# A change to a kernel

A Trainium2 kernel in raw Bass. Each change is traced through the code before it is run; then its result is given, and at the end why.

## The inputs

The reference program's inputs, by name, type and shape:

~~~text
x: float32 [32, 256, 256]
adj: float32 [256, 256]
L0_gnn_w3_w: float32 [256, 512]
L0_gnn_w3_b: float32 [256]
L0_gnn_u3_w: float32 [256, 256]
L0_gnn_u3_b: float32 [256]
L0_gnn_w4_w: float32 [256, 512]
L0_gnn_w4_b: float32 [256]
L0_gnn_w5_w: float32 [256, 512]
L0_gnn_w5_b: float32 [256]
L0_gnn_u5_w: float32 [256, 256]
L0_gnn_u5_b: float32 [256]
L1_gnn_Wq: float32 [256, 256]
L1_gnn_Wk: float32 [256, 256]
L1_gnn_Wv: float32 [256, 256]
L2_gnn_weight: float32 [256, 256]
L2_gnn_bias: float32 [256]
L3_gnn_weight: float32 [256, 256]
L3_gnn_bias: float32 [256]
~~~

## The kernel

This version passes the check below. Parts that the changes do not touch are left out, as marked.

~~~python
from contextlib import ExitStack
import concourse.bass as bass
from concourse import mybir
P = 128
F32 = mybir.dt.float32
F32R = mybir.dt.float32r
ALU = mybir.AluOpType
ACT = mybir.ActivationFunctionType
AX = mybir.AxisListType
EPS = 1e-5
TINY = 1.1754944e-38
class Split:
    def __init__(self, hi, lo):
        self.hi, self.lo = hi, lo
class State:
    def __init__(self, sb, sem, name, full, by_graph):
        self.feat = sb(f"{name}_feat", full)
        self.feat_hi, self.feat_lo = sb(f"{name}_feat_hi", full, F32R), sb(f"{name}_feat_lo", full, F32R)
        self.node_hi, self.node_lo = sb(f"{name}_node_hi", by_graph, F32R), sb(f"{name}_node_lo", by_graph, F32R)
        self.s_feat = sem(f"{name}_s_feat")
        self.s_feat_hi, self.s_feat_lo = sem(f"{name}_s_feat_hi"), sem(f"{name}_s_feat_lo")
        self.s_turned = sem(f"{name}_s_turned")
        self.s_blocks, self.s_moved = sem(f"{name}_s_blocks"), sem(f"{name}_s_moved")
        self.s_node_hi, self.s_node_lo = sem(f"{name}_s_node_hi"), sem(f"{name}_s_node_lo")
# ... lines 25 to 27 left out
        self.ps0, self.ps1 = psum(f"{name}_ps0", full), psum(f"{name}_ps1", full)
# ... lines 29 to 49 left out
class Layers:
    def __init__(self, sb, sem, name, lane, per_graph, input_t, s_input_t, pair_before, sum_split, normed, result, v,
                 rel_split, sq_sum):
        self.ps0, self.ps1 = lane.ps0, lane.ps1
# ... lines 54 to 56 left out
        self.sum_t = lane.cand
        self.sum_hi, self.sum_lo = sum_split
        self.normed = normed
        self.result = result
        self.x_hi, self.x_lo = per_graph(lane.a_hi), per_graph(lane.a_lo)
        self.y_hi, self.y_lo = per_graph(lane.rh_hi), per_graph(lane.rh_lo)
        self.v_hi, self.v_lo = v
        self.rel, self.rel_sq = per_graph(lane.gate), per_graph(lane.z)
        self.rel_hi, self.rel_lo = rel_split
        self.sq_sum = sq_sum
        G, N = sq_sum.shape[1:]
        C = N // P
        self.stats = sb(name + "_stats", [P, G, C, 6])
        self.moments = sb(name + "_moments", [P, G, C, 2])
        self.pad = sb(name + "_pad", [P, G])
        self.var_eps = sb(name + "_var_eps", [P, G, C])
        self.rstd = sb(name + "_rstd", [P, G, C])
        self.inv_var = sb(name + "_inv_var", [P, G, C])
        self.std = sb(name + "_std", [P, G, C])
        self.norm_sq = sb(name + "_norm_sq", [P, G, C])
        self.norm_inv = sb(name + "_norm_inv", [P, G, C])
        self.s_residual = sem(name + "_layer_residual")
        self.s_sum_t = sem(name + "_layer_sum_t")
        self.s_sum_hi = sem(name + "_layer_sum_hi")
        self.s_sum_lo = sem(name + "_layer_sum_lo")
        self.s_sum_turned = sem(name + "_layer_sum_turned")
        self.s_inv_var = sem(name + "_layer_inv_var")
        self.s_std = sem(name + "_layer_std")
        self.s_sum = sem(name + "_layer_sum")
        self.s_stats = sem(name + "_layer_stats")
        self.s_moments = sem(name + "_layer_moments")
        self.s_var = sem(name + "_layer_var")
        self.s_rstd = sem(name + "_layer_rstd")
        self.s_normed = sem(name + "_layer_normed")
# ... lines 91 to 93 left out
        self.s_v = sem(name + "_layer_v")
        self.s_v_hi = sem(name + "_layer_v_hi")
        self.s_v_lo = sem(name + "_layer_v_lo")
        self.s_rel = sem(name + "_layer_rel")
        self.s_masked = sem(name + "_layer_masked")
# ... lines 99 to 113 left out
def build(nc, x, adj, w3_w, w3_b, u3_w, u3_b, w4_w, w4_b, w5_w, w5_b, u5_w, u5_b, wq, wk, wv,
          l2_w, l2_b, l3_w, l3_b, out):
    B, N, D = x.shape
    C = N // P
    G = 2
    T = G * N
    PAIRS = B // G
    assert N == D and C == 2 and T == 512
    LAST = PAIRS - 1
# ... lines 123 to 126 left out
    with ExitStack() as ctx:
        def sb(name, shape, dt=F32):
            return ctx.enter_context(nc.sbuf_tensor(name, shape, dt))
        def sem(name):
            return ctx.enter_context(nc.semaphore(name))
        def split_matrix(name):
            return Split(sb(name + "_hi", [P, C, D], F32R), sb(name + "_lo", [P, C, D], F32R))
# ... lines 134 to 145 left out
        adj_nat = sb("adj_nat", [P, C, N])
# ... lines 147 to 161 left out
        def psum(name, shape):
            return ctx.enter_context(nc.psum_tensor(name, shape, F32))
# ... lines 164 to 166 left out
        back = Lane(sb, psum, sem, "b", state_b, [P, C, T])
        def per_graph(t):
            return t[:].rearrange("p c (k n) -> p c k n", k=C)
        def quarters(t):
            return t[:].rearrange("p c (u n) -> p (c u) n", u=2)
        state_f.blocks, state_f.moved = quarters(front.gate), quarters(front.z)
# ... lines 173 to 177 left out
        def nodes(name, dt=F32):
            return sb(name, [P, G, C, D], dt)
        main = Layers(sb, sem, "b", back, per_graph, input_t, s_input_t, 0,
                      (sb("sum_hi", [P, C, T], F32R), sb("sum_lo", [P, C, T], F32R)), nodes("normed"), nodes("result"),
                      (nodes("v_hi", F32R), nodes("v_lo", F32R)), (nodes("rel_hi", F32R), nodes("rel_lo", F32R)),
                      sb("sq_sum", [P, G, N]))
        last_pair = Layers(sb, sem, "f", front, per_graph, x_front[:].rearrange("p g c d -> p g (c d)"), s_input_t, LAST,
                           (state_b.feat_hi, state_b.feat_lo), per_graph(state_f.feat), per_graph(front.gate),
                           (per_graph(state_f.feat_hi), per_graph(state_f.feat_lo)), (state_f.node_hi, state_f.node_lo),
                           front.cand[:, 0, :].rearrange("p (g n) -> p g n", g=G))
        w3_nat, w4_nat, w5_nat = back.gate[:], back.z[:], back.kept[:]
        flat = lambda t: t[:].rearrange("p g c d -> p (g c) d")
        halves = lambda t: (t[:, 0].rearrange("p (c d) -> p c d", c=C), t[:, 1].rearrange("p (c d) -> p c d", c=C))
        u3_nat, u5_nat = halves(back.cand)
# ... lines 192 to 195 left out
        s_stored = sem("s_stored")
# ... lines 197 to 202 left out
        def upto(n, k=1):
            return 2 * n + k + 1
        def ln(q, j, g):
            return 8 * q + 2 * j + g + 1
        def conv(q, j, g=1):
            return 4 * q + 2 * j + g + 1
        prepared = [adjT, u3T, w4T, w34T, w5T, u5T, wvT, wqk, norm_adjT]
        def prep_bank(i):
            ps = (back.ps0, back.ps1)[i // 2 % 2]
            return ps[:, i % 2, :].rearrange("p (c n) -> p c n", c=C)
        def later(n):
            return not (isinstance(n, int) and n == 0)
        block = ctx.enter_context(nc.Block())
        @block.sync
        def _(sp):
            def rows(w):
                return w.rearrange("(c p) d -> p c d", p=P)
# ... lines 220 to 225 left out
            sp.dma_start(u5_nat, rows(u5_w)).then_inc(s_load["u5"], 16)
            sp.dma_start(wv_nat, rows(wv)).then_inc(s_load["v"], 16)
            sp.dma_start(wq_nat, rows(wq)).then_inc(s_load["qk"], 16)
            sp.dma_start(wk_nat, rows(wk)).then_inc(s_load["qk"], 16)
            sp.dma_start(w2_nat, rows(l2_w)).then_inc(s_load["l23"], 16)
            sp.dma_start(w3s_nat, rows(l3_w)).then_inc(s_load["l23"], 16)
            def load_front(p):
                if not later(p - 1):
                    sp.wait_ge(s_in_turned, upto(0))
                sp.wait_ge(state_f.s_node_lo, upto(2 * p - 2))
                sp.dma_start(x_front[:], x_pairs[p]).then_inc(s_x_front, 16)
            def load_blocks(p):
                if later(p - 1):
                    sp.wait_ge(state_f.s_feat, upto(2 * p - 2))
                for b in range(4):
                    sp.dma_start(x_blocks[32 * b:32 * b + 32].rearrange("k c (r i) -> k c r i", i=32),
                                 x_turnable[p, b]).then_inc(s_x_blocks, 16)
            def keep_input(p):
                sp.wait_ge(state_f.s_feat, upto(2 * p))
                if later(p):
                    sp.wait_ge(main.s_residual, upto(p - 1))
                sp.dma_start(input_t[:], state_f.feat[:]).then_inc(s_input_t, 16)
            def keep_last_input():
                sp.wait_ge(state_f.s_feat, upto(2 * LAST))
                sp.wait_ge(state_f.s_node_lo, upto(2 * LAST))
                sp.dma_start(last_pair.input_t, state_f.feat[:]).then_inc(s_input_t, 16)
            def move_blocks(S, turn):
                sp.wait_ge(S.s_blocks, 2 * turn)
                for a in range(4):
                    for b in range(4):
                        sp.dma_start(S.moved[32 * a:32 * a + 32, b],
                                     S.blocks[32 * b:32 * b + 32, a]).then_inc(S.s_moved, 16)
            def store(Y, q):
                sp.wait_ge(Y.s_normed, ln(q, 3, 1))
                sp.dma_start(out_pairs[q + Y.pair_before], Y.result[:]).then_inc(s_stored, 16)
            load_front(1)
            load_blocks(1)
            keep_input(0)
            with sp.Fori(1, LAST) as p:
                load_front(p + 1)
                load_blocks(p + 1)
                keep_input(p)
                move_blocks(state_f, p)
                store(main, p - 1)
            keep_last_input()
            store(main, LAST - 1)
            store(last_pair, 0)
            sp.wait_ge(s_stored, 16 * PAIRS)
        @block.gpsimd
        def _(pool):
            pool.memset(ident[:], 0.0).then_inc(s_consts, 1)
            pool.memset(ones[:], 1.0).then_inc(s_consts, 1)
            pool.memset(neg_half[:], -0.5).then_inc(s_consts, 1)
            pool.memset(eps[:], EPS).then_inc(s_consts, 1)
            pool.wait_ge(s_consts, 4)
            pool.affine_select(out=ident[:], in_=ident[:], compare_op=ALU.not_equal, fill=1.0, base=0,
                               pattern=[[-1, P]], channel_multiplier=1).then_inc(s_consts, 1)
            def inverse_std(Y, q, j, g):
                pool.wait_ge(Y.s_moments, ln(q, j, g))
                pool.tensor_tensor(Y.var_eps[:, g], Y.moments[:, g, :, 1], eps[:], ALU.add).then_inc(Y.s_var, 1)
                pool.wait_ge(Y.s_var, ln(q, j, g))
                pool.tensor_tensor(Y.rstd[:, g], Y.var_eps[:, g], neg_half[:], ALU.pow).then_inc(Y.s_rstd, 1)
                if j == 0:
                    pool.wait_ge(Y.s_rstd, ln(q, 0, g))
                    pool.tensor_tensor(Y.inv_var[:, g], Y.rstd[:, g], Y.rstd[:, g], ALU.mult).then_inc(Y.s_inv_var, 1)
                    pool.tensor_tensor(Y.std[:, g], Y.var_eps[:, g], Y.rstd[:, g], ALU.mult).then_inc(Y.s_std, 1)
            def inverse_norm(Y, q, g):
                pool.wait_ge(Y.s_norm_sq, upto(q, g))
                pool.tensor_tensor(Y.norm_inv[:, g], Y.norm_sq[:, g], neg_half[:], ALU.pow).then_inc(Y.s_norm_inv, 1)
            def body(q):
                for k in range(2):
                    inverse_std(main, q, 0, k)
                for k in range(2):
                    inverse_norm(main, q, k)
                for k in range(2):
                    inverse_std(main, q, 1, k)
                for k in range(2):
                    inverse_std(main, q, 2, k)
                for k in range(2):
                    inverse_std(main, q, 3, k)
# ... lines 306 to 336 left out
        def _(pe):
            def product(bank, stationary, moving, start=True, stop=True):
                terms = [(s, m) for (sh, sl), (mh, ml) in zip(stationary, moving)
                         for s, m in ((sh, mh), (sh, ml), (sl, mh))]
                for i, (s, m) in enumerate(terms):
                    last = pe.matmul(bank, s, m, start=start and i == 0, stop=stop and i == len(terms) - 1,
                                     skip_group_check=True)
                return last
            def columns(m, k):
                return [(m.hi[:, c, k * P:(k + 1) * P], m.lo[:, c, k * P:(k + 1) * P]) for c in range(C)]
            def whole(m):
                return [(m.hi[:, c, :], m.lo[:, c, :]) for c in range(C)]
            def graph_columns(hi, lo, g, k):
                return [(hi[:, g, c, k * P:(k + 1) * P], lo[:, g, c, k * P:(k + 1) * P]) for c in range(C)]
            def graph_whole(hi, lo, g):
                return [(hi[:, g, c, :], lo[:, g, c, :]) for c in range(C)]
            def turn_matrix(i, src):
                bank = prep_bank(i)
                for k in range(C):
                    for c in range(C):
                        last = pe.transpose(bank[:, k, c * P:(c + 1) * P], src[:, c, k * P:(k + 1) * P], ident[:])
                last.then_inc(s_prep, 1)
            def query_key_matrix():
                bank = prep_bank(7)
                for k in range(C):
                    for c in range(C):
                        last = pe.matmul(bank[:, k, :], wq_nat[:, c, k * P:(k + 1) * P], wk_nat[:, c, :],
                                         start=c == 0, stop=c == C - 1)
                last.then_inc(s_prep, 1)
            def turn_first(k):
                pe.wait_ge(s_x_front, 16)
                for g in range(G):
                    for c in range(C):
                        last = pe.transpose(front.ps0[:, k, g * N + c * P:g * N + (c + 1) * P],
                                            x_front[:, g, c, k * P:(k + 1) * P], ident[:])
                last.then_inc(s_in_turned, 1)
            def mix(L, n, k, pair=None):
                S = L.state
                pe.wait_ge(S.s_node_lo, upto(n))
                if L is back and later(n):
                    pe.wait_ge(main.s_ax_lo, conv(n - 1, 1, k))
                if pair is not None and later(pair):
                    pe.wait_ge(state_b.s_node_lo, upto(pair - 1, k))
                for g in range(G):
                    last = product(L.ps1[:, k, g * N:(g + 1) * N],
                                   graph_columns(S.node_hi, S.node_lo, g, k), whole(adjT))
                last.then_inc(L.s_mixed, 1)
            def base(L, n, k, pair=None):
                S = L.state
                if pair is not None:
                    pe.wait_ge(front.s_z, upto(n - 1, k))
                pe.wait_ge(S.s_feat_lo, upto(n))
                if L is back and later(n):
                    pe.wait_ge(main.s_normed, ln(n - 1, 3, k))
                product(L.ps0[:, k], columns(u3T, k),
                        [(S.feat_hi[:, c], S.feat_lo[:, c]) for c in range(C)], stop=False).then_inc(L.s_base, 1)
            def mixed(L):
                return [(L.a_hi[:, c], L.a_lo[:, c]) for c in range(C)]
            def reset(L, n, k):
                pe.wait_ge(L.s_a_lo, upto(n))
                product(L.ps0[:, k], columns(w4T, k), mixed(L), start=False).then_inc(L.s_reset, 1)
            def update(L, n, k):
                pe.wait_ge(L.s_r, upto(n, k))
                product(L.ps0[:, k], columns(w34T, k), mixed(L), start=False).then_inc(L.s_update, 1)
            def candidate_mixed(L, n, k):
                pe.wait_ge(L.s_a_lo, upto(n))
                product(L.ps1[:, k], columns(w5T, k), mixed(L), stop=False)
            def candidate_reset(L, n, k):
                pe.wait_ge(L.s_rh_lo, upto(n))
                product(L.ps1[:, k], columns(u5T, k), [(L.rh_hi[:, c], L.rh_lo[:, c]) for c in range(C)],
                        start=False).then_inc(L.s_cand, 1)
            def turn(ps1, g, feat, done):
                for c in range(C):
                    for k in range(C):
                        last = pe.transpose(ps1[:, g, c * D + k * P:c * D + (k + 1) * P],
                                            feat[:, k, g * N + c * P:g * N + (c + 1) * P], ident[:])
                last.then_inc(done, 1)
            def turn_h(S, v, g):
                pe.wait_ge(S.s_feat, upto(v))
                turn(front.ps1, g, S.feat, S.s_turned)
            def turn_sum(Y, q, g):
                pe.wait_ge(Y.s_sum_t, upto(q))
                turn(Y.ps1, g, Y.sum_t, Y.s_sum_turned)
            def sum_whole(Y, g):
                return [(Y.sum_hi[:, c, g * N:(g + 1) * N], Y.sum_lo[:, c, g * N:(g + 1) * N]) for c in range(C)]
            def sum_columns(Y, g, k):
                at = g * N + k * P
                return [(Y.sum_hi[:, c, at:at + P], Y.sum_lo[:, c, at:at + P]) for c in range(C)]
            def keys(Y, q, g):
                pe.wait_ge(Y.s_sum_lo, upto(q))
                for k in range(C):
                    last = product(Y.ps0[:, g, k * N:(k + 1) * N], columns(wqk, k), sum_whole(Y, g))
                last.then_inc(Y.s_y, 1)
            def values(Y, q, g):
                pe.wait_ge(Y.s_sum_lo, upto(q))
                pe.wait_ge(Y.s_normed, ln(q, 0, g))
                for c in range(C):
                    last = product(Y.ps1[:, g, c * D:(c + 1) * D], sum_columns(Y, g, c), whole(wvT))
                last.then_inc(Y.s_v, 1)
            def relate(Y, q, g):
                pe.wait_ge(Y.s_y_lo, upto(q, g))
                for c in range(C):
                    last = product(Y.ps0[:, g, c * N:(c + 1) * N], sum_columns(Y, g, c),
                                   graph_whole(Y.y_hi, Y.y_lo, g))
                last.then_inc(Y.s_rel, 1)
            def sum_squares(Y, q, g):
                pe.wait_ge(Y.s_v_lo, upto(q, g))
                pe.wait_ge(Y.s_sq_sum, upto(q, g))
                for c in range(C):
                    last = pe.matmul(Y.ps1[:, g, 2 * c:2 * c + 2], Y.sq_sum[:, g, c * P:(c + 1) * P], ones[:],
                                     start=True, stop=True, skip_group_check=True)
                last.then_inc(Y.s_norm, 1)
            def attend(Y, q, g):
                pe.wait_ge(Y.s_v_lo, upto(q, g))
                pe.wait_ge(Y.s_rel_lo, upto(q, g))
                for c in range(C):
                    last = product(Y.ps0[:, g, c * D:(c + 1) * D], graph_columns(Y.rel_hi, Y.rel_lo, g, c),
                                   graph_whole(Y.v_hi, Y.v_lo, g), start=c == 0)
                last.then_inc(Y.s_attended, 1)
            def mix_nodes(Y, q, j, g):
                pe.wait_ge(Y.s_x_lo, conv(q, j, g))
                if j == 0:
                    pe.wait_ge(Y.s_norm_sq, upto(q, g))
                for k in range(C):
                    last = product(Y.ps1[:, g, k * N:(k + 1) * N], graph_columns(Y.x_hi, Y.x_lo, g, k),
                                   whole((adjT, norm_adjT)[j]))
                last.then_inc(Y.s_ax, 1)
            def convolve(Y, q, j, g):
                pe.wait_ge(Y.s_filled, conv(q, j, g))
                pe.wait_ge(Y.s_ax_lo, conv(q, j, g))
                for c in range(C):
                    last = product(Y.ps0[:, g, c * D:(c + 1) * D], graph_columns(Y.y_hi, Y.y_lo, g, c),
                                   whole((w2s, w3s)[j]), start=False)
                last.then_inc(Y.s_conv, 1)
            def body(p, q):
# ... lines 472 to 485 left out
                for k in range(2):
                    base(front, 2 * p, k, p)
                reset(front, 2 * p, 0)
                turn_sum(main, q, 0)
                reset(front, 2 * p, 1)
                turn_sum(main, q, 1)
                update(front, 2 * p, 0)
                candidate_mixed(front, 2 * p, 0)
                keys(main, q, 0)
# ... lines 495 to 529 left out
            def finish():
# ... lines 531 to 586 left out
                keys(main, LAST - 1, 1)
                for k in range(2):
                    turn_sum(last_pair, 0, k)
                values(main, LAST - 1, 0)
                keys(last_pair, 0, 0)
                relate(main, LAST - 1, 1)
                sum_squares(main, LAST - 1, 0)
                relate(last_pair, 0, 0)
                attend(main, LAST - 1, 0)
                values(last_pair, 0, 0)
                keys(last_pair, 0, 1)
                values(last_pair, 0, 1)
                sum_squares(last_pair, 0, 0)
                values(main, LAST - 1, 1)
                attend(last_pair, 0, 0)
                sum_squares(main, LAST - 1, 1)
                relate(last_pair, 0, 1)
# ... lines 604 to 681 left out
        def _(act):
            def copy(dst, src):
                return act.activation(dst, src, ACT.Copy)
# ... lines 685 to 687 left out
            def prep_hi(i):
                act.wait_ge(s_prep, i + 1)
                copy(prepared[i].hi[:], prep_bank(i)).then_inc(s_prep_hi, 1)
            def input_nodes_hi(p, g):
                act.wait_ge(s_x_front, 16 * p + 16)
                if later(p):
                    act.wait_ge(front.s_mixed, upto(2 * p - 1))
                copy(state_f.node_hi[:, g], x_front[:, g]).then_inc(state_f.s_node_hi, 1)
            def first_hi(k):
                act.wait_ge(s_in_turned, upto(0, k))
                copy(state_f.feat_hi[:, k], front.ps0[:, k]).then_inc(state_f.s_feat_hi, 1)
                copy(state_f.feat[:, k], front.ps0[:, k]).then_inc(state_f.s_feat, 1)
            def input_hi(p, k):
                act.wait_ge(front.s_base, upto(2 * p - 1))
                feat_hi(state_f, 2 * p, k)
            def a_hi(L, n, k):
                act.wait_ge(L.s_mixed, upto(n, k))
                copy(L.a_hi[:, k], L.ps1[:, k]).then_inc(L.s_a_hi, 1)
            def reset_gate(L, n, k):
                act.wait_ge(L.s_reset, upto(n, k))
                act.activation(L.gate[:, k], L.ps0[:, k], ACT.Sigmoid, bias=bias_r[:, k:k + 1]).then_inc(L.s_r, 1)
            def rh_hi(L, n, k):
                act.wait_ge(L.s_rh, upto(n, k))
                copy(L.rh_hi[:, k], L.gate[:, k]).then_inc(L.s_rh_hi, 1)
            def update_gate(L, n, k):
                act.wait_ge(L.s_update, upto(n, k))
                act.activation(L.z[:, k], L.ps0[:, k], ACT.Sigmoid, bias=bias_z[:, k:k + 1]).then_inc(L.s_z, 1)
            def candidate(L, n, k):
                act.wait_ge(L.s_cand, upto(n, k))
                act.activation(L.cand[:, k], L.ps1[:, k], ACT.Tanh, bias=bias_c[:, k:k + 1]).then_inc(L.s_tanh, 1)
            def feat_hi(S, v, k):
                act.wait_ge(S.s_feat, upto(v, k))
                if S is state_b and later(v):
                    act.wait_ge(back.s_base, upto(v - 1))
                copy(S.feat_hi[:, k], S.feat[:, k]).then_inc(S.s_feat_hi, 1)
            def node_hi(S, v, g, turned):
                act.wait_ge(S.s_turned, turned)
                if S is state_b and later(v):
                    act.wait_ge(back.s_mixed, upto(v - 1))
                copy(S.node_hi[:, g].rearrange("p c d -> p (c d)"), front.ps1[:, g]).then_inc(S.s_node_hi, 1)
            def moved_hi(S, v, g, turn):
                act.wait_ge(S.s_moved, 256 * turn)
                if S is state_b and later(v):
                    act.wait_ge(back.s_mixed, upto(v - 1))
                rows = S.moved[:, :, g * P:(g + 1) * P].rearrange("p q (u i) -> p u q i", i=32)
                copy(S.node_hi[:, g].rearrange("p h (c q i) -> p (h c) q i", q=4, i=32), rows).then_inc(S.s_node_hi, 1)
            def graph_hi(dst, src, ready, count, g, done):
                act.wait_ge(ready, count)
                copy(dst[:, g].rearrange("p c n -> p (c n)"), src).then_inc(done, 1)
            def sum_hi(Y, q, k):
                act.wait_ge(Y.s_sum_t, upto(q, k))
                copy(Y.sum_hi[:, k], Y.sum_t[:, k]).then_inc(Y.s_sum_hi, 1)
            def keys_hi(Y, q, g):
                graph_hi(Y.y_hi, Y.ps0[:, g], Y.s_y, upto(q, g), g, Y.s_y_hi)
            def values_hi(Y, q, g):
                graph_hi(Y.v_hi, Y.ps1[:, g], Y.s_v, upto(q, g), g, Y.s_v_hi)
            def relation_hi(Y, q, g):
                act.wait_ge(Y.s_masked, upto(q, g))
                copy(Y.rel_hi[:, g], Y.rel[:, g]).then_inc(Y.s_rel_hi, 1)
            def relation_squares(Y, q, g):
                act.wait_ge(Y.s_masked, upto(q, g))
                act.wait_ge(Y.s_std, upto(q, g))
                for c in range(C):
                    last = act.activation(Y.rel_sq[:, g, c], Y.rel[:, g, c], ACT.Square, scale=Y.std[:, g, c:c + 1])
                last.then_inc(Y.s_rel_sq, 1)
            def conv_x_hi(Y, q, j, g):
                act.wait_ge(Y.s_normed, ln(q, j + 1, g))
                copy(Y.x_hi[:, g], Y.normed[:, g]).then_inc(Y.s_x_hi, 1)
            def conv_ax_hi(Y, q, j, g):
                graph_hi(Y.y_hi, Y.ps1[:, g], Y.s_ax, conv(q, j, g), g, Y.s_ax_hi)
# ... lines 758 to 955 left out
        def _(dve):
            def full(t):
                return t.bitcast(F32)
            def prep_lo(i, src):
                dve.wait_ge(s_prep_hi, i + 1)
                m = (prepared + [w2s, w3s])[i]
                dve.tensor_tensor(m.lo[:], src, full(m.hi[:]), ALU.subtract).then_inc(s_prep_lo, 1)
            def sum_halves(w, name):
                dve.wait_ge(s_load[name], 16)
                dve.tensor_tensor(w[:, :, 0:D], w[:, :, 0:D], w[:, :, D:2 * D], ALU.add).then_inc(s_halves, 1)
            def update_minus_reset():
                dve.wait_ge(s_halves, 2)
                dve.tensor_tensor(w3_nat[:, :, 0:D], w3_nat[:, :, 0:D], w4_nat[:, :, 0:D],
                                  ALU.subtract).then_inc(s_halves, 1)
# ... lines 970 to 982 left out
            def a_lo(L, n, k):
                dve.wait_ge(L.s_a_hi, upto(n, k))
                dve.tensor_tensor(L.a_lo[:, k], L.ps1[:, k], full(L.a_hi[:, k]), ALU.subtract).then_inc(L.s_a_lo, 1)
            def reset_h(L, n, k):
                dve.wait_ge(L.state.s_feat, upto(n, k))
                dve.wait_ge(L.s_r, upto(n, k))
                dve.tensor_tensor(L.gate[:, k], L.gate[:, k], L.state.feat[:, k], ALU.mult).then_inc(L.s_rh, 1)
            def rh_lo(L, n, k):
                dve.wait_ge(L.s_rh_hi, upto(n, k))
                dve.tensor_tensor(L.rh_lo[:, k], L.gate[:, k], full(L.rh_hi[:, k]), ALU.subtract).then_inc(L.s_rh_lo, 1)
            def keep(L, n, k):
                dve.wait_ge(L.state.s_feat, upto(n, k))
                dve.wait_ge(L.s_z, upto(n, k))
                dve.scalar_tensor_tensor(L.kept[:, k], L.z[:, k], 1.0, L.state.feat[:, k], ALU.subtract,
                                         ALU.mult).then_inc(L.s_kept, 1)
            def candidate_part(L, n, k):
                dve.wait_ge(L.s_tanh, upto(n, k))
                dve.tensor_tensor(L.cand[:, k], L.z[:, k], L.cand[:, k], ALU.mult).then_inc(L.s_zc, 1)
            def new_h(L, n, k, dst, done):
                dve.wait_ge(L.s_kept, upto(n, k))
                dve.wait_ge(L.s_zc, upto(n, k))
                dve.tensor_tensor(dst[:, k], L.cand[:, k], L.kept[:, k], ALU.subtract).then_inc(done, 1)
            def first_h(p, k):
                dve.wait_ge(s_input_t, 16 * p + 16)
                new_h(front, 2 * p, k, state_f.feat, state_f.s_feat)
            def residual(Y, L, q, n, k):
                dve.wait_ge(L.s_kept, upto(n, k))
                dve.wait_ge(Y.s_input_t, 16 * (q + Y.pair_before) + 16)
                dve.tensor_tensor(Y.kept[:, k], Y.kept[:, k], Y.input_t[:, k], ALU.subtract).then_inc(Y.s_residual, 1)
            def new_sum(Y, q, n, k):
                dve.wait_ge(Y.s_residual, upto(q, k))
                dve.wait_ge(Y.s_zc, upto(n, k))
                dve.tensor_tensor(Y.sum_t[:, k], Y.zc[:, k], Y.kept[:, k], ALU.subtract).then_inc(Y.s_sum_t, 1)
            def hand_over_h(p, k):
                if later(p):
                    dve.wait_ge(back.s_kept, upto(p - 1, k))
                new_h(front, 2 * p + 1, k, state_b.feat, state_b.s_feat)
            def feat_lo(S, v, k):
                dve.wait_ge(S.s_feat_hi, upto(v, k))
                dve.tensor_tensor(S.feat_lo[:, k], S.feat[:, k], full(S.feat_hi[:, k]),
                                  ALU.subtract).then_inc(S.s_feat_lo, 1)
            def node_lo(S, v, g):
                dve.wait_ge(S.s_node_hi, upto(v, g))
                dve.tensor_tensor(S.node_lo[:, g], front.ps1[:, g].rearrange("p (c d) -> p c d", c=C),
                                  full(S.node_hi[:, g]), ALU.subtract).then_inc(S.s_node_lo, 1)
            def turn_state(S, v, c):
                dve.wait_ge(S.s_feat, upto(v, c))
                out = S.blocks.rearrange("p q (u c i) -> p u q c i", c=C, i=32)[:, :, :, c]
                dve.transpose(out, S.feat[:, c].rearrange("p (u q i) -> p u q i", q=4, i=32)).then_inc(S.s_blocks, 1)
            def moved_lo(S, v, g):
                dve.wait_ge(S.s_node_hi, upto(v, g))
                rows = S.moved[:, :, g * P:(g + 1) * P].rearrange("p q (u i) -> p u q i", i=32)
                def cells(t):
                    return t[:, g].rearrange("p h (c q i) -> p (h c) q i", q=4, i=32)
                dve.tensor_tensor(cells(S.node_lo), rows, full(cells(S.node_hi)), ALU.subtract).then_inc(S.s_node_lo, 1)
            def input_nodes_lo(p, g):
                dve.wait_ge(state_f.s_node_hi, upto(2 * p, g))
                dve.tensor_tensor(state_f.node_lo[:, g], x_front[:, g], full(state_f.node_hi[:, g]),
                                  ALU.subtract).then_inc(state_f.s_node_lo, 1)
            def turn_blocks(p, k):
                dve.wait_ge(s_x_blocks, 64 * p)
                dve.transpose(state_f.feat[:, k], x_blocks[:, k]).then_inc(state_f.s_feat, 1)
            def input_lo(p, k):
                feat_lo(state_f, 2 * p, k)
            def layer_sum(Y, j, g, c):
                if j == 1:
                    return Y.normed[:, g, c]
                return (Y.ps1 if j == 0 else Y.ps0)[:, g, c * D:(c + 1) * D]
            def stats_of(Y, q, j, g):
                if j == 0:
                    dve.wait_ge(Y.s_sum_turned, upto(q, g))
                elif j == 1:
                    dve.wait_ge(Y.s_sum, upto(q, g))
                else:
                    dve.wait_ge(Y.s_conv, conv(q, j - 2, g))
                for c in range(C):
                    last = dve.bn_stats(Y.stats[:, g, c], layer_sum(Y, j, g, c))
                last.then_inc(Y.s_stats, 1)
            def moments_of(Y, q, j, g):
                dve.wait_ge(Y.s_stats, ln(q, j, g))
                dve.memset(Y.pad[:, g:g + 1], 0.0)
                for c in range(C):
                    last = dve.bn_aggr(Y.moments[:, g, c], Y.stats[:, g, c])
                last.then_inc(Y.s_moments, 1)
            def normalise(Y, q, j, g):
                dve.wait_ge(Y.s_rstd, ln(q, j, g))
                dst = Y.result if j == 3 else Y.normed
                if j == 3 and later(q):
                    dve.wait_ge(s_stored, 16 * q)
                for c in range(C):
                    last = dve.tensor_scalar(dst[:, g, c], layer_sum(Y, j, g, c), Y.moments[:, g, c, 0:1],
                                             Y.rstd[:, g, c:c + 1], ALU.subtract, ALU.mult)
                last.then_inc(Y.s_normed, 1)
            def graph_bank(ps, g):
                return ps[:, g].rearrange("p (c d) -> p c d", c=C)
            def sum_attended(Y, q, g):
                dve.wait_ge(Y.s_norm_inv, upto(q, g))
                dve.wait_ge(Y.s_attended, upto(q, g))
                for c in range(C):
                    last = dve.scalar_tensor_tensor(Y.normed[:, g, c], Y.ps0[:, g, c * D:(c + 1) * D],
                                                    Y.norm_inv[:, g, c:c + 1], Y.normed[:, g, c], ALU.mult, ALU.add)
                last.then_inc(Y.s_sum, 1)
            def fill(Y, q, j, g):
                dve.wait_ge(Y.s_normed, ln(q, j + 1, g))
                dve.tensor_tensor(graph_bank(Y.ps0, g), Y.normed[:, g], bias_out[:, j], ALU.add).then_inc(Y.s_filled, 1)
            def graph_lo(lo, hi, src, ready, count, g, done):
                dve.wait_ge(ready, count)
                dve.tensor_tensor(lo[:, g], src, full(hi[:, g]), ALU.subtract).then_inc(done, 1)
            def sum_lo(Y, q, k):
                dve.wait_ge(Y.s_sum_hi, upto(q, k))
                dve.tensor_tensor(Y.sum_lo[:, k], Y.sum_t[:, k], full(Y.sum_hi[:, k]), ALU.subtract).then_inc(Y.s_sum_lo, 1)
            def keys_lo(Y, q, g):
                graph_lo(Y.y_lo, Y.y_hi, graph_bank(Y.ps0, g), Y.s_y_hi, upto(q, g), g, Y.s_y_lo)
            def values_lo(Y, q, g):
                graph_lo(Y.v_lo, Y.v_hi, graph_bank(Y.ps1, g), Y.s_v_hi, upto(q, g), g, Y.s_v_lo)
            def mask(Y, q, g):
                dve.wait_ge(Y.s_rel, upto(q, g))
                dve.wait_ge(Y.s_inv_var, upto(q, g))
                for c in range(C):
                    last = dve.scalar_tensor_tensor(Y.rel[:, g, c], Y.ps0[:, g, c * N:(c + 1) * N],
                                                    Y.inv_var[:, g, c:c + 1], adj_nat[:, c], ALU.mult, ALU.mult)
                last.then_inc(Y.s_masked, 1)
            def relation_lo(Y, q, g):
                graph_lo(Y.rel_lo, Y.rel_hi, Y.rel[:, g], Y.s_rel_hi, upto(q, g), g, Y.s_rel_lo)
            def squares_sum(Y, q, g):
                dve.wait_ge(Y.s_rel_sq, upto(q, g))
                dve.tensor_tensor(Y.sq_sum[:, g], Y.rel_sq[:, g, 0], Y.rel_sq[:, g, 1], ALU.add).then_inc(Y.s_sq_sum, 1)
            def norms(Y, q, g):
                dve.wait_ge(Y.s_norm, upto(q, g))
                dve.tensor_copy(Y.norm_sq[:, g], Y.ps1[:, g, 0:2 * C:2]).then_inc(Y.s_norm_sq, 1)
            def conv_x_lo(Y, q, j, g):
                graph_lo(Y.x_lo, Y.x_hi, Y.normed[:, g], Y.s_x_hi, conv(q, j, g), g, Y.s_x_lo)
            def conv_ax_lo(Y, q, j, g):
                graph_lo(Y.y_lo, Y.y_hi, graph_bank(Y.ps1, g), Y.s_ax_hi, conv(q, j, g), g, Y.s_ax_lo)
            def body(p, q):
# ... lines 1118 to 1131 left out
                candidate_part(back, q, 0)
                input_lo(p, 1)
                new_sum(main, q, q, 0)
                for k in range(2):
                    a_lo(front, 2 * p, k)
                residual(main, back, q, q, 1)
                candidate_part(back, q, 1)
                new_sum(main, q, q, 1)
                reset_h(front, 2 * p, 0)
                sum_lo(main, q, 0)
                stats_of(main, q, 0, 0)
                sum_lo(main, q, 1)
# ... lines 1144 to 1223 left out
            def finish():
# ... lines 1225 to 1275 left out
                a_lo(front, 2 * LAST + 2, 0)
                new_sum(main, LAST - 1, LAST - 1, 1)
                a_lo(front, 2 * LAST + 2, 1)
                stats_of(main, LAST - 1, 0, 0)
                sum_lo(main, LAST - 1, 0)
                reset_h(front, 2 * LAST + 2, 0)
                sum_lo(main, LAST - 1, 1)
                moments_of(main, LAST - 1, 0, 0)
                stats_of(main, LAST - 1, 0, 1)
                reset_h(front, 2 * LAST + 2, 1)
                moments_of(main, LAST - 1, 0, 1)
                rh_lo(front, 2 * LAST + 2, 0)
                normalise(main, LAST - 1, 0, 0)
                rh_lo(front, 2 * LAST + 2, 1)
                normalise(main, LAST - 1, 0, 1)
                keep(front, 2 * LAST + 2, 0)
                residual(last_pair, front, 0, 2 * LAST + 2, 0)
                keep(front, 2 * LAST + 2, 1)
# ... lines 1294 to 1298 left out
                sum_lo(last_pair, 0, 0)
                new_sum(last_pair, 0, 2 * LAST + 2, 1)
                mask(main, LAST - 1, 0)
                stats_of(last_pair, 0, 0, 0)
                sum_lo(last_pair, 0, 1)
                keys_lo(main, LAST - 1, 1)
                stats_of(last_pair, 0, 0, 1)
                moments_of(last_pair, 0, 0, 0)
                squares_sum(main, LAST - 1, 0)
                values_lo(main, LAST - 1, 0)
                keys_lo(last_pair, 0, 0)
                relation_lo(main, LAST - 1, 0)
                norms(main, LAST - 1, 0)
                normalise(last_pair, 0, 0, 0)
                moments_of(last_pair, 0, 0, 1)
                mask(main, LAST - 1, 1)
                mask(last_pair, 0, 0)
                normalise(last_pair, 0, 0, 1)
                sum_attended(main, LAST - 1, 0)
                squares_sum(last_pair, 0, 0)
                stats_of(main, LAST - 1, 1, 0)
# ... lines 1320 to 1468 left out
_INS = ["x", "adj", "L0_gnn_w3_w", "L0_gnn_w3_b", "L0_gnn_u3_w", "L0_gnn_u3_b", "L0_gnn_w4_w", "L0_gnn_w4_b",
        "L0_gnn_w5_w", "L0_gnn_w5_b", "L0_gnn_u5_w", "L0_gnn_u5_b", "L1_gnn_Wq", "L1_gnn_Wk", "L1_gnn_Wv",
        "L2_gnn_weight", "L2_gnn_bias", "L3_gnn_weight", "L3_gnn_bias"]
def kernel(**inputs):
# ... lines 1473 to 1477 left out
    for name in _INS:
        a = _np.ascontiguousarray(inputs[name])
        arrays[f"in_{name}"] = a
        args.append(nc.dram_tensor(f"in_{name}", a.shape, mybir.dt.from_np(a.dtype), kind="ExternalInput").ap())
    shape = inputs["x"].shape
    args.append(nc.dram_tensor("out_0", shape, F32, kind="ExternalOutput").ap())
# ... lines 1484 to 1487 left out
~~~

## The check

Each version is built for the chip and then run in the instruction-level simulator with its race detector on. The run must end, and the outputs must be finite and agree with the reference within bounds. A version can fail by a data race, a semaphore race, a deadlock, NaN or inf, wrong values, a read of memory that it has not written, or a refusal by the build. The simulator fills memory that was never written with NaN and refuses most reads of bytes that still belong to an earlier tile. The race detector takes semaphore waits and drains, with what follows from them, as order. Queue order serves between TensorE's matmuls and transposes, except in the row-tile case below; on another engine it does not order a compute instruction's write after an earlier compute instruction's read, whatever the distance. It also counts as data races, when nothing orders them, two engines on one PSUM bank and 32-partition quadrant, reads included; two matmuls from different row tiles of one tiling mode into one bank and quadrant; and two Pool instructions in which different Q7 cores both read or both write the same 16 partitions, the cores being counted from each operand's start partition. A wait on an engine's compute instruction covers its earlier compute instructions. Most reads of SBUF or PSUM bytes last written under another tensor's name are refused, padding included.

## Change 1, to the kernel above

~~~diff
--- before.py
+++ after.py
@@ -72,7 +72,6 @@
         self.var_eps = sb(name + "_var_eps", [P, G, C])
         self.rstd = sb(name + "_rstd", [P, G, C])
         self.inv_var = sb(name + "_inv_var", [P, G, C])
-        self.std = sb(name + "_std", [P, G, C])
         self.norm_sq = sb(name + "_norm_sq", [P, G, C])
         self.norm_inv = sb(name + "_norm_inv", [P, G, C])
         self.s_residual = sem(name + "_layer_residual")
@@ -81,7 +80,7 @@
         self.s_sum_lo = sem(name + "_layer_sum_lo")
         self.s_sum_turned = sem(name + "_layer_sum_turned")
         self.s_inv_var = sem(name + "_layer_inv_var")
-        self.s_std = sem(name + "_layer_std")
+        self.s_sum_blocks, self.s_sum_moved = sem(name + "_layer_sum_blocks"), sem(name + "_layer_sum_moved")
         self.s_sum = sem(name + "_layer_sum")
         self.s_stats = sem(name + "_layer_stats")
         self.s_moments = sem(name + "_layer_moments")
@@ -185,6 +184,7 @@
                            (state_b.feat_hi, state_b.feat_lo), per_graph(state_f.feat), per_graph(front.gate),
                            (per_graph(state_f.feat_hi), per_graph(state_f.feat_lo)), (state_f.node_hi, state_f.node_lo),
                            front.cand[:, 0, :].rearrange("p (g n) -> p g n", g=G))
+        main.sum_blocks, main.sum_moved = quarters(back.z), main.result[:].rearrange("p g c d -> p (g c) d")
         w3_nat, w4_nat, w5_nat = back.gate[:], back.z[:], back.kept[:]
         flat = lambda t: t[:].rearrange("p g c d -> p (g c) d")
         halves = lambda t: (t[:, 0].rearrange("p (c d) -> p c d", c=C), t[:, 1].rearrange("p (c d) -> p c d", c=C))
@@ -255,6 +255,12 @@
                     for b in range(4):
                         sp.dma_start(S.moved[32 * a:32 * a + 32, b],
                                      S.blocks[32 * b:32 * b + 32, a]).then_inc(S.s_moved, 16)
+            def move_sum(Y, q):
+                sp.wait_ge(Y.s_sum_blocks, upto(q))
+                for a in range(4):
+                    for b in range(4):
+                        sp.dma_start(Y.sum_moved[32 * a:32 * a + 32, b],
+                                     Y.sum_blocks[32 * b:32 * b + 32, a]).then_inc(Y.s_sum_moved, 16)
             def store(Y, q):
                 sp.wait_ge(Y.s_normed, ln(q, 3, 1))
                 sp.dma_start(out_pairs[q + Y.pair_before], Y.result[:]).then_inc(s_stored, 16)
@@ -265,6 +271,7 @@
                 load_front(p + 1)
                 load_blocks(p + 1)
                 keep_input(p)
+                move_sum(main, p - 1)
                 move_blocks(state_f, p)
                 store(main, p - 1)
             keep_last_input()
@@ -288,7 +295,6 @@
                 if j == 0:
                     pool.wait_ge(Y.s_rstd, ln(q, 0, g))
                     pool.tensor_tensor(Y.inv_var[:, g], Y.rstd[:, g], Y.rstd[:, g], ALU.mult).then_inc(Y.s_inv_var, 1)
-                    pool.tensor_tensor(Y.std[:, g], Y.var_eps[:, g], Y.rstd[:, g], ALU.mult).then_inc(Y.s_std, 1)
             def inverse_norm(Y, q, g):
                 pool.wait_ge(Y.s_norm_sq, upto(q, g))
                 pool.tensor_tensor(Y.norm_inv[:, g], Y.norm_sq[:, g], neg_half[:], ALU.pow).then_inc(Y.s_norm_inv, 1)
@@ -427,9 +433,10 @@
                 for k in range(C):
                     last = product(Y.ps0[:, g, k * N:(k + 1) * N], columns(wqk, k), sum_whole(Y, g))
                 last.then_inc(Y.s_y, 1)
-            def values(Y, q, g):
+            def values(Y, q, g, turned=False):
                 pe.wait_ge(Y.s_sum_lo, upto(q))
-                pe.wait_ge(Y.s_normed, ln(q, 0, g))
+                if turned:
+                    pe.wait_ge(Y.s_normed, ln(q, 0, g))
                 for c in range(C):
                     last = product(Y.ps1[:, g, c * D:(c + 1) * D], sum_columns(Y, g, c), whole(wvT))
                 last.then_inc(Y.s_v, 1)
@@ -486,9 +493,7 @@
                 for k in range(2):
                     base(front, 2 * p, k, p)
                 reset(front, 2 * p, 0)
-                turn_sum(main, q, 0)
                 reset(front, 2 * p, 1)
-                turn_sum(main, q, 1)
                 update(front, 2 * p, 0)
                 candidate_mixed(front, 2 * p, 0)
                 keys(main, q, 0)
@@ -587,17 +592,17 @@
                 keys(main, LAST - 1, 1)
                 for k in range(2):
                     turn_sum(last_pair, 0, k)
-                values(main, LAST - 1, 0)
+                values(main, LAST - 1, 0, True)
                 keys(last_pair, 0, 0)
                 relate(main, LAST - 1, 1)
                 sum_squares(main, LAST - 1, 0)
                 relate(last_pair, 0, 0)
                 attend(main, LAST - 1, 0)
-                values(last_pair, 0, 0)
+                values(last_pair, 0, 0, True)
                 keys(last_pair, 0, 1)
-                values(last_pair, 0, 1)
+                values(last_pair, 0, 1, True)
                 sum_squares(last_pair, 0, 0)
-                values(main, LAST - 1, 1)
+                values(main, LAST - 1, 1, True)
                 attend(last_pair, 0, 0)
                 sum_squares(main, LAST - 1, 1)
                 relate(last_pair, 0, 1)
@@ -740,15 +745,20 @@
             def keys_hi(Y, q, g):
                 graph_hi(Y.y_hi, Y.ps0[:, g], Y.s_y, upto(q, g), g, Y.s_y_hi)
             def values_hi(Y, q, g):
-                graph_hi(Y.v_hi, Y.ps1[:, g], Y.s_v, upto(q, g), g, Y.s_v_hi)
+                act.wait_ge(Y.s_v, upto(q, g))
+                act.wait_ge(Y.s_inv_var, upto(q, g))
+                for c in range(C):
+                    last = act.activation(Y.v_hi[:, g, c], Y.ps1[:, g, c * D:(c + 1) * D], ACT.Copy,
+                                          scale=Y.inv_var[:, g, c:c + 1])
+                last.then_inc(Y.s_v_hi, 1)
             def relation_hi(Y, q, g):
                 act.wait_ge(Y.s_masked, upto(q, g))
                 copy(Y.rel_hi[:, g], Y.rel[:, g]).then_inc(Y.s_rel_hi, 1)
             def relation_squares(Y, q, g):
                 act.wait_ge(Y.s_masked, upto(q, g))
-                act.wait_ge(Y.s_std, upto(q, g))
+                act.wait_ge(Y.s_rstd, ln(q, 0, g))
                 for c in range(C):
-                    last = act.activation(Y.rel_sq[:, g, c], Y.rel[:, g, c], ACT.Square, scale=Y.std[:, g, c:c + 1])
+                    last = act.activation(Y.rel_sq[:, g, c], Y.rel[:, g, c], ACT.Square, scale=Y.rstd[:, g, c:c + 1])
                 last.then_inc(Y.s_rel_sq, 1)
             def conv_x_hi(Y, q, j, g):
                 act.wait_ge(Y.s_normed, ln(q, j + 1, g))
@@ -1044,19 +1054,31 @@
                 dve.transpose(state_f.feat[:, k], x_blocks[:, k]).then_inc(state_f.s_feat, 1)
             def input_lo(p, k):
                 feat_lo(state_f, 2 * p, k)
+            def turn_sum_blocks(Y, q, c):
+                dve.wait_ge(Y.s_sum_t, upto(q, c))
+                if later(q):
+                    dve.wait_ge(s_stored, 16 * q)
+                out = Y.sum_blocks.rearrange("p q (u c i) -> p u q c i", c=C, i=32)[:, :, :, c]
+                dve.transpose(out, Y.sum_t[:, c].rearrange("p (u q i) -> p u q i", q=4, i=32)).then_inc(Y.s_sum_blocks, 1)
+            def moved_rows(Y, g, c):
+                at = 64 * (C * g + c)
+                return Y.sum_moved[:, :, at:at + 64]
             def layer_sum(Y, j, g, c):
                 if j == 1:
                     return Y.normed[:, g, c]
                 return (Y.ps1 if j == 0 else Y.ps0)[:, g, c * D:(c + 1) * D]
-            def stats_of(Y, q, j, g):
-                if j == 0:
-                    dve.wait_ge(Y.s_sum_turned, upto(q, g))
+            def stats_of(Y, q, j, g, turned=False):
+                if j == 0 and turned:
+                    dve.wait_ge(Y.s_sum_turned, g + 1)
+                elif j == 0:
+                    dve.wait_ge(Y.s_sum_moved, 256 * q + 256)
                 elif j == 1:
                     dve.wait_ge(Y.s_sum, upto(q, g))
                 else:
                     dve.wait_ge(Y.s_conv, conv(q, j - 2, g))
                 for c in range(C):
-                    last = dve.bn_stats(Y.stats[:, g, c], layer_sum(Y, j, g, c))
+                    src = layer_sum(Y, j, g, c) if j or turned else moved_rows(Y, g, c)
+                    last = dve.bn_stats(Y.stats[:, g, c], src)
                 last.then_inc(Y.s_stats, 1)
             def moments_of(Y, q, j, g):
                 dve.wait_ge(Y.s_stats, ln(q, j, g))
@@ -1064,14 +1086,18 @@
                 for c in range(C):
                     last = dve.bn_aggr(Y.moments[:, g, c], Y.stats[:, g, c])
                 last.then_inc(Y.s_moments, 1)
-            def normalise(Y, q, j, g):
+            def normalise(Y, q, j, g, turned=False):
                 dve.wait_ge(Y.s_rstd, ln(q, j, g))
                 dst = Y.result if j == 3 else Y.normed
                 if j == 3 and later(q):
                     dve.wait_ge(s_stored, 16 * q)
                 for c in range(C):
-                    last = dve.tensor_scalar(dst[:, g, c], layer_sum(Y, j, g, c), Y.moments[:, g, c, 0:1],
-                                             Y.rstd[:, g, c:c + 1], ALU.subtract, ALU.mult)
+                    src, cells = layer_sum(Y, j, g, c), dst[:, g, c]
+                    if j == 0 and not turned:
+                        src = moved_rows(Y, g, c).rearrange("p b (h i) -> p h b i", i=32)
+                        cells = cells.rearrange("p (h b i) -> p h b i", b=4, i=32)
+                    last = dve.tensor_scalar(cells, src, Y.moments[:, g, c, 0:1], Y.rstd[:, g, c:c + 1],
+                                             ALU.subtract, ALU.mult)
                 last.then_inc(Y.s_normed, 1)
             def graph_bank(ps, g):
                 return ps[:, g].rearrange("p (c d) -> p c d", c=C)
@@ -1094,14 +1120,15 @@
             def keys_lo(Y, q, g):
                 graph_lo(Y.y_lo, Y.y_hi, graph_bank(Y.ps0, g), Y.s_y_hi, upto(q, g), g, Y.s_y_lo)
             def values_lo(Y, q, g):
-                graph_lo(Y.v_lo, Y.v_hi, graph_bank(Y.ps1, g), Y.s_v_hi, upto(q, g), g, Y.s_v_lo)
+                dve.wait_ge(Y.s_v_hi, upto(q, g))
+                for c in range(C):
+                    last = dve.scalar_tensor_tensor(Y.v_lo[:, g, c], Y.ps1[:, g, c * D:(c + 1) * D],
+                                                    Y.inv_var[:, g, c:c + 1], full(Y.v_hi[:, g, c]), ALU.mult,
+                                                    ALU.subtract)
+                last.then_inc(Y.s_v_lo, 1)
             def mask(Y, q, g):
                 dve.wait_ge(Y.s_rel, upto(q, g))
-                dve.wait_ge(Y.s_inv_var, upto(q, g))
-                for c in range(C):
-                    last = dve.scalar_tensor_tensor(Y.rel[:, g, c], Y.ps0[:, g, c * N:(c + 1) * N],
-                                                    Y.inv_var[:, g, c:c + 1], adj_nat[:, c], ALU.mult, ALU.mult)
-                last.then_inc(Y.s_masked, 1)
+                dve.tensor_tensor(Y.rel[:, g], graph_bank(Y.ps0, g), adj_nat[:], ALU.mult).then_inc(Y.s_masked, 1)
             def relation_lo(Y, q, g):
                 graph_lo(Y.rel_lo, Y.rel_hi, Y.rel[:, g], Y.s_rel_hi, upto(q, g), g, Y.s_rel_lo)
             def squares_sum(Y, q, g):
@@ -1132,11 +1159,13 @@
                 candidate_part(back, q, 0)
                 input_lo(p, 1)
                 new_sum(main, q, q, 0)
+                turn_sum_blocks(main, q, 0)
                 for k in range(2):
                     a_lo(front, 2 * p, k)
                 residual(main, back, q, q, 1)
                 candidate_part(back, q, 1)
                 new_sum(main, q, q, 1)
+                turn_sum_blocks(main, q, 1)
                 reset_h(front, 2 * p, 0)
                 sum_lo(main, q, 0)
                 stats_of(main, q, 0, 0)
@@ -1276,18 +1305,18 @@
                 a_lo(front, 2 * LAST + 2, 0)
                 new_sum(main, LAST - 1, LAST - 1, 1)
                 a_lo(front, 2 * LAST + 2, 1)
-                stats_of(main, LAST - 1, 0, 0)
+                stats_of(main, LAST - 1, 0, 0, True)
                 sum_lo(main, LAST - 1, 0)
                 reset_h(front, 2 * LAST + 2, 0)
                 sum_lo(main, LAST - 1, 1)
                 moments_of(main, LAST - 1, 0, 0)
-                stats_of(main, LAST - 1, 0, 1)
+                stats_of(main, LAST - 1, 0, 1, True)
                 reset_h(front, 2 * LAST + 2, 1)
                 moments_of(main, LAST - 1, 0, 1)
                 rh_lo(front, 2 * LAST + 2, 0)
-                normalise(main, LAST - 1, 0, 0)
+                normalise(main, LAST - 1, 0, 0, True)
                 rh_lo(front, 2 * LAST + 2, 1)
-                normalise(main, LAST - 1, 0, 1)
+                normalise(main, LAST - 1, 0, 1, True)
                 keep(front, 2 * LAST + 2, 0)
                 residual(last_pair, front, 0, 2 * LAST + 2, 0)
                 keep(front, 2 * LAST + 2, 1)
@@ -1299,21 +1328,21 @@
                 sum_lo(last_pair, 0, 0)
                 new_sum(last_pair, 0, 2 * LAST + 2, 1)
                 mask(main, LAST - 1, 0)
-                stats_of(last_pair, 0, 0, 0)
+                stats_of(last_pair, 0, 0, 0, True)
                 sum_lo(last_pair, 0, 1)
                 keys_lo(main, LAST - 1, 1)
-                stats_of(last_pair, 0, 0, 1)
+                stats_of(last_pair, 0, 0, 1, True)
                 moments_of(last_pair, 0, 0, 0)
                 squares_sum(main, LAST - 1, 0)
                 values_lo(main, LAST - 1, 0)
                 keys_lo(last_pair, 0, 0)
                 relation_lo(main, LAST - 1, 0)
                 norms(main, LAST - 1, 0)
-                normalise(last_pair, 0, 0, 0)
+                normalise(last_pair, 0, 0, 0, True)
                 moments_of(last_pair, 0, 0, 1)
                 mask(main, LAST - 1, 1)
                 mask(last_pair, 0, 0)
-                normalise(last_pair, 0, 0, 1)
+                normalise(last_pair, 0, 0, 1, True)
                 sum_attended(main, LAST - 1, 0)
                 squares_sum(last_pair, 0, 0)
                 stats_of(main, LAST - 1, 1, 0)
~~~

### Trace

1. The hunks, in order.
- `Layers`: `std` and `s_std` go; `s_sum_blocks` and `s_sum_moved` come.
- `build`: `main.sum_blocks = quarters(back.z)`; `main.sum_moved` is a view of `main.result`, `[P, 4, 256]`.
- SP: `move_sum` adds 16 DMAs, called in the loop between `keep_input(p)` and `move_blocks`.
- Pool: the `std` product goes.
- PE: `values` waits on `s_normed` only when `turned`; two `turn_sum(main, q, ...)` leave the body; `finish` passes `True`.
- ACT: `values_hi` scales by `inv_var`; `relation_squares` scales by `rstd`.
- DVE: `turn_sum_blocks` and `moved_rows` are new; `stats_of` and `normalise` read moved rows; `values_lo` scales by `inv_var`; `mask` becomes one `tensor_tensor`; the body gains two transposes; `finish` passes `True`.

2. Removed `std`. The old square was (rel·inv_var·std)², with inv_var = rstd² and std = var_eps·rstd = 1/rstd, so (rel·rstd)². The new one squares unscaled `rel` times `rstd`, giving the same number. `relation_squares` waits `s_rstd` at `ln(q, 0, g)`, the increment of the writer. The printed uses of `std` are all gone. This closes.

3. Moved scale. `attend` contracts the partition axis of `rel` with that of `v`; both are indexed there by node (g, c, partition). A row factor `inv_var[:, g, c]` may sit on either side. `values_hi` waits `s_inv_var`; `values_lo` waits `s_v_hi`, which follows that wait. ps1·inv_var − v_hi is the right low part. The operands are one PSUM tensor, one SBUF tensor and a [P,1] scalar, which the Trainium skill's PSUM page allows for VectorE.

4. Does dropping `s_normed` free `ps1` too early for `values`? In the body nothing is transposed into `ps1` by `turn_sum` any more. The earlier reader of back's `ps1` is the ACT `candidate`, and `s_sum_lo` at `upto(q)` = 2q+1 follows tanh, candidate part, sum and split for k=0. For g=0 that covers bank 0. For g=1 the call passes `upto(q)` inside `keys` and `values` with q only, so the printed count is 2q+1; the reader of bank 1 is `candidate(back, q, 1)`.

5. Step 4 read `upto` wrongly: `upto(n, k=1)` defaults to k=1, so `upto(q)` is 2q+2. Both halves are covered, and bank 1's tanh is done before `values`. That closes for g=0 and g=1.

6. Semaphore totals. `turn_sum_blocks` increments `s_sum_blocks` twice a pair; `move_sum` waits `upto(q)` = 2q+2, so 2 at q=0 and 4 at q=1. The 16 DMAs add 256 in all, and `stats_of` waits 256q+256: 256, then 512. Only a full total is waited for, and the next set of DMAs cannot begin before the next pair's transposes. In `finish`, `s_sum_turned` of `main` starts at 0, since the body no longer increments it, so `g + 1` fits; for `last_pair` it was already g+1.

7. Reuse of `result`. At q=0 no store has run. At q=1 the transpose waits `s_stored` 16, from `store(main, 0)` in the trip before; then the DMAs write. `normalise` at j=3 overwrites rows that j=0 read on the same engine; its `s_rstd` wait at `ln(q, 3, g)` follows Pool, then `s_moments`, then DVE work after j=0, so the earlier reads are covered. SP reaches `store(main, p - 1)` after `move_sum(main, p - 1)`, and no printed wait there closes a cycle.

8. Reuse of `back.z` after the move. `relation_squares` writes `rel_sq`, a view of `z`, only after `s_rstd`, hence after `stats_of` has seen all 256 DMA counts. The DMA reads are over by then.

9. Reuse of `back.z` before the move: which bytes does the first transpose write? `quarters` is `"p c (u n) -> p (c u) n"` with u=2; `back.z` is [P, 2, 512], so quarters 0 and 1 are `z[:, 0]`, and quarters 2 and 3 are `z[:, 1]`. The output is `"p q (u c i) -> p u q c i"` taken at `[:, :, :, c]`: 4 values of u, all 4 of q, 32 of i. For c=0 the elements are 256q + 64u + i. At q=2 these are 512 + 64u + i, that is, columns 0–31, 64–95 and so on of `z[:, 1]`. One call thus writes half of each of the two z halves.

10. Who still needs `z[:, 1]`? The body order is printed: `candidate_part(back, q, 0)`, `input_lo(p, 1)`, `new_sum(main, q, q, 0)`, `turn_sum_blocks(main, q, 0)`, two `a_lo(front, ...)`, `residual(main, back, q, q, 1)`, `candidate_part(back, q, 1)`. The last reads `L.z[:, 1]` in `tensor_tensor(L.cand[:, k], L.z[:, k], L.cand[:, k], ALU.mult)`. The gate there has by now been half replaced by turned sums, or is being replaced.

11. Is the read ordered after that write by a wait? `candidate_part(back, q, 1)` waits `s_tanh` at 2q+2, raised by ACT after `s_cand`, raised by PE after back's `s_rh_lo`; none of these printed links waits on `s_sum_blocks` or a later DVE increment. `residual` waits `s_kept` and the input DMA, which needs only `s_feat` and the residual of pair q−1. `a_lo` waits `s_a_hi`, fed from `s_mixed`. The only printed waits on `s_sum_blocks` are SP's, at 2q+2, which needs the second transpose, later still. So DVE writes `z[:, 1]` and DVE reads it with no semaphore between. The Trainium skill's VectorE page states that the pipeline drain does not make a same-engine read after write safe, and the check counts only waits and drains as order on this engine.

12. Is it only the first trip? No: `body` has the same calls each time, for q=0, a middle q, and the last loop trip. Whether the write happens early or late, the candidate for k=1 has lost its gate: if the write lands first, the values are wrong as well.

13. Other new operands: `turn_sum_blocks` has the shape of `turn_state`, 4x4x32 each side. `moved_rows` is [P, 4, 64] for `bn_stats` and is rearranged to 2x4x32 for `normalise`, 256 elements each side. `mask` takes `graph_bank` and `adj_nat[:]`, both [P, 2, 256]. No size fault shows. Lines of `body` and `Lane` are left out; the calls in step 10 are consecutive and printed.

14. Weighing. The certain fault is the overlap of `sum_blocks` with the still live `back.z[:, 1]`. It should be reported first as an unordered read after write in SBUF, while the run is still going; the wrong values it also implies would be seen only on comparing outputs. Should the detector accept the queue order for this pair, wrong values remain. The forecast is a data race.

Verdict before the run: it fails with a data race (chance of passing: 4 in 100).

### Result

The version failed with a data race.

~~~text
RaceCondition: Single-core race (core 0)
READ(b_z) without proper synchronization with prior op WRITE(b_z) which is DVE instruction #90, but this READ is only synchronized with DVE instructions through #89.
Prior Instruction I-3492 : DVE StreamTranspose wait:S[b_layer_sum_t]>=1 out=[dt.float32@b_z_set:[[1024, 128], [64, 4], [256, 4], [1, 32]]] in=[dt.float32@b_cand_set:[[1024, 128], [1, 512]]]  update:S[b_layer_sum_blocks]++1
Current Instruction I-3501 : DVE TensorTensor wait:S[b_s_tanh]>=2 out=[dt.float32@b_cand_set+512:[[1024, 128], [1, 512]]] in=[dt.float32@b_z_set+512:[[1024, 128], [1, 512]], dt.float32@b_cand_set+512:[[1024, 128], [1, 512]]] op=AluOpType.mult  update:S[b_s_zc]++1
~~~

## Trying a fix

Steps 9 to 11 found it: DVE #90, I-3492, is `turn_sum_blocks(main, q, 0)`; I-3501 is `candidate_part(back, q, 1)`, reading `b_z` from element 512. A wait alone would preserve wrong values; both transposes must follow that read, behind `s_sum_t` at `upto(q)`.

~~~diff
--- before.py
+++ after.py
@@ -1056,5 +1056,5 @@
                 feat_lo(state_f, 2 * p, k)
             def turn_sum_blocks(Y, q, c):
-                dve.wait_ge(Y.s_sum_t, upto(q, c))
+                dve.wait_ge(Y.s_sum_t, upto(q))
                 if later(q):
                     dve.wait_ge(s_stored, 16 * q)
@@ -1160,5 +1160,4 @@
                 input_lo(p, 1)
                 new_sum(main, q, q, 0)
-                turn_sum_blocks(main, q, 0)
                 for k in range(2):
                     a_lo(front, 2 * p, k)
@@ -1166,5 +1165,6 @@
                 candidate_part(back, q, 1)
                 new_sum(main, q, q, 1)
-                turn_sum_blocks(main, q, 1)
+                for c in range(C):
+                    turn_sum_blocks(main, q, c)
                 reset_h(front, 2 * p, 0)
                 sum_lo(main, q, 0)
~~~

The wait at 2q+2 covers the second `new_sum`, hence both gate reads and `keep`, before either transpose writes `back.z`. `move_sum` already needed both transposes, so its count stands and no printed cycle appears. The two transposes now have no wait between them, but write disjoint columns. Remaining risks are left-out readers or orders in the body, and the multi-dimensional `bn_stats` input, which the first run never reached. Passing is more likely than not. Chance of passing: 72 in 100.

The patched version passed the check.

The pass confirms that the gate is intact when read and that the `bn_stats` shape and the order of calls hold; it was not run on a chip. The patch cures the fault. It gives up the place of the first transpose ahead of `a_lo`, `residual` and `candidate_part`; scratch outside `back.z` could keep that order, if SBUF has room. Neither the move of the calls nor the wider wait was tested alone. The "must" of the try is too strong for the wider wait: if main's `s_zc` is that of `back`, which a left-out line sets, the second `new_sum` already makes DVE wait for it at 2q+2, and this puts both moved transposes behind the gate read. The wider wait without the move would stop DVE at the first call, on a count that its own later `new_sum` raises.

## Why change 1 failed

The rule comes from the check and from the Trainium skill's VectorE page: on this engine, queue order does not make a read after a write safe. Before the change, the printed writers of a live `back.z` were `update_gate`, ordered by `s_z`, and `relation_squares`, behind `s_masked` and so behind both `new_sum` calls.

A chip would be harmed: two `a_lo` and `residual` stand between, so the read likely meets turned sums (not run).

The trace in hindsight. Steps 9 to 11 decided it: they found the overlap, the printed order of calls and the missing wait.

Step 4 is false in "the printed count is 2q+1": `upto(q)` is 2q+2, as step 5 corrects. Step 12 is false in "Whether the write happens early or late, the candidate for k=1 has lost its gate": a write landing after the read would leave that product right.

Step 6's claim that main's `s_sum_turned` starts `finish` at 0 rests partly on left-out body lines. The patched version keeps the moved scale, the dropped `std` and the semaphore counts, which settles steps 2, 3 and 6 for the check.

To carry over. When a change places a scratch view over a buffer in use, expand the view's rearrange into flat offsets and compare each call's footprint with every part still to be read; here a call for half 0 wrote into both halves.
